# Modulated delta-rule and FIR token mixer followed by softmax attention

A Trainium2 kernel in raw Bass, and a series of changes to it. Each change is traced through the code, then its result is given.

The kernel runs a sequence of `nc.Block()`s over 8 batches of 512 tokens. Each engine has its own program in a block, and most large buffers are rows of `slab` and `hT` that are reused from block to block. Inside a block, semaphores order the engines, and the `link` made by `chain` makes an engine wait for its own last instruction. The attention block is a software pipeline: `stage(k, r, ...)` prepares batch k+2, finds row maxima for batch k+1 and finishes batch k, with three rotating `qstack`, `kstack` and `vaug` buffers; stages -2, -1, 6 and 7 stand outside a `Fori` of two trips of three stages. Rows 0:96 of `kstack` hold bf16 pieces of the keys, and rows 96:98 hold ones that `scoresT` multiplies with the last two rows of `qstack`.

## The inputs

The reference program's inputs, by name, type and shape:

~~~text
L0_attn_hidden_states: float32 [8, 512, 128]
L0_attn_Wq: float32 [128, 128]
L0_attn_Wk: float32 [128, 128]
L0_attn_Wv: float32 [128, 128]
L0_attn_Wb: float32 [4, 128]
L0_attn_qconv_w: float32 [128, 4]
L0_attn_kconv_w: float32 [128, 4]
L0_attn_vconv_w: float32 [128, 4]
L0_attn_fir_short_w: float32 [4, 32, 3]
L0_attn_fir_long_w: float32 [4, 32, 63]
L0_attn_gate_w1: float32 [256, 160]
L0_attn_gate_b1: float32 [256]
L0_attn_gate_w2: float32 [16, 256]
L0_attn_log_temp: float32 [4]
L0_attn_base_bias: float32 [4, 4]
L0_attn_floor_raw: float32 [4, 4]
L0_attn_onorm_w: float32 [32]
L0_attn_Wo: float32 [128, 128]
L0_ffn_router_prob: float32 [4, 256, 4]
L0_ffn_norm_w: float32 [128]
L0_ffn_norm_b: float32 [128]
L0_ffn_q_w: float32 [128, 128]
L0_ffn_q_b: float32 [128]
L0_ffn_k_w: float32 [128, 128]
L0_ffn_k_b: float32 [128]
L0_ffn_v_w: float32 [128, 128]
L0_ffn_v_b: float32 [128]
L0_ffn_o_w: float32 [128, 128]
L0_ffn_o_b: float32 [128]
L0_c: float32 [8, 128]
L0_wmod: float32 [128, 768]
~~~

## The kernel

This version passes the check below. Parts that the changes do not touch are left out, as marked.

~~~python
from contextlib import ExitStack
import numpy as np
import concourse.bass as bass
from concourse import mybir
F32 = mybir.dt.float32
BF16 = mybir.dt.bfloat16
ALU = mybir.AluOpType
ACT = mybir.ActivationFunctionType
AX = mybir.AxisListType.X
P = 128
B, T, D = 8, 512, 128
NT = B * T // P
TPB = T // P
H, DH = 4, 32
C = 32
NCH = B * T // C
CPB = T // C
TAPS = 4
SHORT, LONG = 3, 63
WIN = C + LONG - 1
FH, FD = 8, 16
LN_EPS = 1e-5
HID = 256
ROW = 4096
C_IDENT, C_BONES, C_NEGA, C_CAUSAL, C_EYE, C_QUARTER, C_END = 0, 128, 256, 288, 320, 352, 356
# ... lines 26 to 28 left out
    def link(self, ins):
        self.n += 1
        ins.then_inc(self.sem, 1)
        self.engine.wait_ge(self.sem, self.n)
# ... lines 33 to 37 left out
def build(nc, a, out, stop=99):
    with ExitStack() as ctx:
        def sb(name, shape, dt=F32):
            return ctx.enter_context(nc.sbuf_tensor(name, shape, dt))
        def sem(name):
            return ctx.enter_context(nc.semaphore(name))
        psum = ctx.enter_context(nc.psum_tensor("psum", [P, 8, 512], F32))
# ... lines 45 to 61 left out
        order = {}
        def chain(engine, s):
            if s not in order:
                order[s] = [0]
            count = order[s]
            def link(ins):
                count[0] += 1
                ins.then_inc(s, 1)
                engine.wait_ge(s, count[0])
            return link
        v_dram = nc.dram_tensor("v_padded", (B, LONG - 1 + T, D), F32, kind="Internal")
        a_dram = nc.dram_tensor("a_scratch", (NT, P, P), F32, kind="Internal").ap()
        t_dram = nc.dram_tensor("t_scratch", (NT, P, P), F32, kind="Internal").ap()
        h_dram = nc.dram_tensor("h_kept", (P, B, T), F32, kind="Internal").ap()
# ... lines 76 to 91 left out
            def _(sp):
                for g in range(4):
                    sp.dma_start(xN[:, 8 * g:8 * g + 8, :],
                                 a["x"][8 * g:8 * g + 8].rearrange("t p d -> p t d")).then_inc(s_x[g], 16)
            @block.gpsimd
            def _(pool):
                pool.memset(eps[:, 0:1], LN_EPS).then_inc(s_eps, 1)
                pool.memset(eps[:, 1:2], 1e-6).then_inc(s_eps, 1)
                pool.memset(eps[:, 2:3], 1.0).then_inc(s_eps, 1)
# ... lines 101 to 118 left out
            def _(pe):
                pe.wait_ge(s_silu, 1)
                for k in range(2):
                    m = pe.matmul(bank[0][:, k * B:(k + 1) * B], wmodF[:, k, :], cT[:], start=True, stop=True)
                m.then_inc(s_mod, 1)
# ... lines 124 to 161 left out
        with nc.Block() as block:
# ... lines 163 to 183 left out
            def _(act):
# ... lines 185 to 189 left out
                for n, (kind, b) in enumerate(outputs):
                    act.wait_ge(s_pe, n + 1)
                    o, cols = bank[n % 8][:], slice(T * b, T * b + T)
                    if kind == "t":
                        act.activation(hT[:, b, :], o, ACT.Identity,
                                       bias=modF[:, 0, b:b + 1], scale=modF[:, 1, b:b + 1]).then_inc(s_evac, 1)
                    elif kind == "vt":
# ... lines 197 to 208 left out
            def _(dve):
                link = chain(dve, chain_dve)
                for b in range(B):
                    dve.wait_ge(s_tap, 3 * b + 3)
# ... lines 213 to 226 left out
            def _(pool):
                for b in range(B):
                    cols = slice(T * b, T * b + T)
                    pool.wait_ge(s_act2, 3 * b + 3)
                    pool.tensor_tensor(sqk[:, cols], ks[:, cols], ks[:, cols], ALU.mult)
                    pool.tensor_tensor(sqq[:, cols], qs[:, cols], qs[:, cols], ALU.mult)
                    pool.wait_ge(s_bt, b + 1)
                    pool.tensor_tensor(vb[:, cols], vT[:, cols], bt[:, cols], ALU.mult).then_inc(s_pool2, 1)
            @block.sync
            def _(sp):
                for b in range(B):
                    sp.dma_start(v_dram.ap()[b, 0:LONG - 1, :], a["zeros"]).then_inc(s_vout, 16)
                for b in range(B):
                    sp.wait_ge(*evacuations(outputs.index(("vt", b))))
                    sp.dma_start(v_dram.ap()[b, LONG - 1:, :].rearrange("(t p) d -> p t d", p=P), vnat[:, b, :, :]).then_inc(s_vout, 16)
                sp.wait_ge(s_vout, 32 * B)
# ... lines 243 to 249 left out
        X = slab[:, 10, :]
        s_ss, s_ln, s_rs, s_qn, s_knorm, s_kb, s_g, s_ga, s_adma, s_xdma = (
            sem(x) for x in ("s_ss", "s_ln", "s_rs", "s_qn", "s_knorm", "s_kb", "s_g", "s_ga", "s_adma", "s_xdma"))
        TG = 8
        s_hout, s_hin = sem("s_hout"), sem("s_hin")
        with nc.Block() as block:
            @block.tensor
            def _(pe):
# ... lines 258 to 271 left out
                for n in range(2 * B):
# ... lines 273 to 275 left out
                    pe.matmul(bank[n % 4][:], bones, src[:, T * b:T * b + T], start=True, stop=True).then_inc(s_ss, 1)
                    if n >= 8 and n % 4 == 3:
                        products((n - 8) // 4)
                products(2)
                products(3)
            @block.scalar
            def _(act):
                act.preload_act_table_set("natural_log_exp_and_others")
                def exponent(n):
                    b, f = n // 2, (sqk, sqq)[n % 2]
                    act.wait_ge(s_ln, n + 1)
                    act.activation(f[:, T * b:T * b + T], f[:, T * b:T * b + T], ACT.Exp, scale=-0.5).then_inc(s_rs, 1)
                for n in range(2 * B):
                    b, f = n // 2, (sqk, sqq)[n % 2]
                    act.wait_ge(s_ss, n + 1)
                    act.activation(f[:, T * b:T * b + T], bank[n % 4][:], ACT.Ln, bias=eps_l2).then_inc(s_ln, 1)
                    if n:
                        exponent(n - 1)
                exponent(2 * B - 1)
            @block.gpsimd
            def _(pool):
                for b in range(B):
                    cols = slice(T * b, T * b + T)
                    pool.wait_ge(s_rs, 2 * b + 2)
                    pool.tensor_tensor(sqq[:, cols], qs[:, cols], sqq[:, cols], ALU.mult).then_inc(s_qn, 1)
# ... lines 301 to 320 left out
            def _(sp):
                sp.dma_start(h_dram, hT[:]).then_inc(s_hout, 16)
                for g in range(NT // TG):
                    sp.wait_ge(s_ga, H * (g + 1))
                    sp.dma_start(a_dram[TG * g:TG * g + TG].rearrange("t p x -> p t x"),
                                 slab[:, 0, TG * P * g:TG * P * g + TG * P].rearrange("p (t x) -> p t x", x=P)).then_inc(s_adma, 16)
                    sp.wait_ge(s_adma, 16 * (g + 1))
                    sp.dma_start(X[4 * TG * g:4 * TG * (g + 1), :],
                                 a_dram[TG * g:TG * g + TG].rearrange("t (c j) x -> (t c) (j x)", c=4)).then_inc(s_xdma, 16)
                sp.wait_ge(s_xdma, 16 * (NT // TG))
                sp.wait_ge(s_hout, 16)
        X4 = X.rearrange("p (j h i) -> p j h i", h=H, i=C)
        s_xd, s_xp, s_tdma, s_ttdma = sem("s_xd"), sem("s_xp"), sem("s_tdma"), sem("s_ttdma")
        HD = 3
        MAXW = max(m * (C - 1 - m) for m in range(C))
# ... lines 336 to 338 left out
        WC = 2 * CPB
        FIR = 2 * (B // 2)
# ... lines 341 to 344 left out
        def invert(engine, s, h0, h1):
            link = chain(engine, s)
            nh = h1 - h0
            tmp = scratch[:, MAXW * h0:MAXW * h1]
# ... lines 349 to 357 left out
        with nc.Block() as block:
            @block.vector
            def _(dve):
                invert(dve, chain_dve, 0, HD).then_inc(s_xd, 1)
            @block.gpsimd
            def _(pool):
                invert(pool, chain_pool, HD, H).then_inc(s_xp, 1)
            @block.tensor
            def _(pe):
# ... lines 367 to 388 left out
            def _(act):
                for n, (src, b) in enumerate(copies):
                    act.wait_ge(s_xpose, n + 1)
                    tiles = slice(TPB * b, TPB * b + TPB)
                    dst = {"vb": vk[:, tiles, :, 0, :], "kn": ak[:, tiles, :, 1, :], "kb": vk[:, tiles, :, 1, :]}[src]
                    act.activation(dst, bank[6 + n % 2][:].rearrange("p (t h d) -> p t h d", h=H, d=DH), ACT.Copy).then_inc(s_xevac, 1)
                for p in range(B // 2):
                    act.wait_ge(s_fpe, 2 * p + 2)
                    for k in range(2):
                        act.activation(fo[:, 16 * k:16 * k + 16, WC * p:WC * p + WC],
                                       bank[2 * (p % 2) + k][:].rearrange("p (g c) -> p g c", c=WC), ACT.Copy).then_inc(s_fev, 1)
# ... lines 400 to 423 left out
        N = slab[:, 10, :].rearrange("p (c d) -> p c d", d=DH)
        NG = NT // 2
        ak_spread = [hT[:].rearrange("p b t -> p (b t)")[:, 2048 * k:2048 * k + 2048].rearrange(
            "p (n c x) -> p n c x", c=4, x=C) for k in range(2)]
        u_spread = [scratch[:, 1024 * k:1024 * k + 1024].rearrange("p (n c x) -> p n c x", c=4, x=DH) for k in range(2)]
# ... lines 429 to 435 left out
        with nc.Block() as block:
# ... lines 437 to 475 left out
            def _(act):
                def gathered(quad):
                    act.wait_ge(s_pb, 2 * quad + 2)
                    chunks = slice(16 * quad, 16 * quad + 16)
                    act.activation(au[:, chunks, :], bank[4 + quad % 2][:].rearrange("p (c i) -> p c i", i=C), ACT.Copy)
                    act.activation(N[:, chunks, :], bank[6 + quad % 2][:].rearrange("p (c i) -> p c i", i=C), ACT.Copy).then_inc(s_ea, 1)
                for g in range(NG):
                    act.wait_ge(s_u, g + 1)
                    act.activation(uw[:, 2 * g:2 * g + 2].rearrange("p t h k d -> p (t h k d)"), bank[g % 2][:], ACT.Copy).then_inc(s_uw, 1)
                    if g >= 3 and g % 2:
                        gathered((g - 3) // 2)
                gathered(NG // 2 - 1)
            @block.gpsimd
            def _(pool):
                for g in range(1, NG, 2):
                    if g >= 2:
                        pool.wait_ge(s_pb, g - 1)
                    spread_ak(pool, g).then_inc(s_akp, 1)
            @block.vector
            def _(dve):
# ... lines 496 to 504 left out
                for g in range(NG):
# ... lines 506 to 509 left out
                    if g >= 1:
                        subtract(g - 1)
                        if g % 2 and g + 1 < NG:
                            spread_ak(dve, g + 1).then_inc(s_akd, 1)
                subtract(NG - 1)
# ... lines 515 to 540 left out
            def _(dve):
                for c in range(1, CPB - 1):
                    for half in range(2):
                        dve.wait_ge(s_r, 2 * (c - 1) + half + 1)
                        bs = slice(4 * half, 4 * half + 4)
                        dve.tensor_tensor(Nb[:, bs, c, :], Nb[:, bs, c, :],
                                          bank[half][:, 0:4 * DH].rearrange("p (b d) -> p b d", d=DH), ALU.add).then_inc(s_s, 1)
                for b in range(B):
                    dve.wait_ge(s_o, b + 1)
                    cols = slice(T * b + C, T * b + T)
                    dve.tensor_tensor(slab[:, 4, cols], slab[:, 4, cols], bank[2 + b % 4][:, C:], ALU.add).then_inc(s_oe, 1)
# ... lines 552 to 556 left out
        with nc.Block() as block:
# ... lines 558 to 561 left out
            def _(sp):
                sp.dma_start(hT[:], h_dram).then_inc(s_hin, 16)
                for n in (6, 7):
                    evacuated(sp, n)
                for b in range(B):
                    sp.dma_start(v_c[CPB * b:CPB * b + CPB, :],
                                 v_dram.ap()[b, LONG - 1:, :].rearrange("(c j) d -> c (j d)", j=C)).then_inc(s_vc, 16)
                sp.wait_ge(s_vc, 16 * B)
                sp.wait_ge(s_hin, 16)
            @block.gpsimd
            def _(pool):
                pool.dma_start(fsw[:], a["fsw"]).then_inc(s_fw, 16)
            @block.tensor
            def _(pe):
                for n, (kind, g) in enumerate(jobs):
                    o = bank[n % 8]
                    if n >= 8:
                        evacuated(pe, n - 8)
                    if kind == "short" and g == 0:
                        pe.wait_ge(s_sf, 1)
                    for i in range(4):
# ... lines 583 to 605 left out
            def _(act):
                evacuate(act, lambda d, s: act.activation(d, s, ACT.Copy), 0, s_ca, range(len(jobs)))
            @block.vector
            def _(dve):
                evacuate(dve, dve.tensor_copy, 1, s_cd, range(0, 8))
                link = chain(dve, chain_dve)
                r, v = (x.rearrange("p (b t) -> p b t", t=T) for x in (short_f, vT))
                dve.wait_ge(s_fw, 16)
                link(dve.tensor_scalar(r, v, fsw[:, 2:3], None, ALU.mult))
                link(dve.scalar_tensor_tensor(r[:, :, 1:], v[:, :, :T - 1], fsw[:, 1:2], r[:, :, 1:], ALU.mult, ALU.add))
                dve.scalar_tensor_tensor(r[:, :, 2:], v[:, :, :T - 2], fsw[:, 0:1], r[:, :, 2:], ALU.mult, ALU.add).then_inc(s_sf, 1)
                evacuate(dve, dve.tensor_copy, 1, s_cd, range(8, len(jobs)))
        if stop == 8:
            return dump(nc, sem, out, slab, [3, 1, 9, 4])
        paths = [short_c, long_c, delta_c, v_c]
        NP_ = len(paths)
        K16 = H * NP_
        st = slab[:, 10, 0:1024].rearrange("p (j w h k) -> p j w h k", w=NP_, h=H, k=2)
        sums = slab[:, 10, 1024:1536].rearrange("p (w n) -> p w n", w=NP_)
        sqs = slab[:, 10, 1536:2048].rearrange("p (w n) -> p w n", w=NP_)
        m2 = slab[:, 10, 2048:2560].rearrange("p (w n) -> p w n", w=NP_)
        stT = slab[:, 2, 0:1024]
        small = slab[:, 10, 2560:4096]
        w1T, w2T = small[:, 0:HID], small[:, 256:320].rearrange("p (m k) -> p m k", m=2)
        b1 = small[:, 320:322]
        tb = small[:, 322:418].rearrange("p (n k) -> p n k", k=K16)
        fl = small[:, 418:434]
        flt = small[:, 434:450]
        w1s = slab[:, 2, 1024:2048].rearrange("p (i m) -> p i m", i=4)
        s_sqr, s_red, s_gw, s_st, s_stp, s_sta, s_std, s_tmp, s_tv = (
            sem(x) for x in ("s_sqr", "s_red", "s_gw", "s_st", "s_stp", "s_sta", "s_std", "s_tmp", "s_tv"))
        with nc.Block() as block:
            @block.sync
            def _(sp):
                for dst, name in ((w1T, "w1T"), (w2T, "w2T"), (b1, "b1"), (w1s, "w1s")):
                    sp.dma_start(dst, a[name]).then_inc(s_gw, 16)
                sp.dma_start(tb[:, 0:2, :], a["temp_bias"].partition_broadcast(P)).then_inc(s_gw, 16)
                sp.dma_start(fl, a["floor"].partition_broadcast(P)).then_inc(s_gw, 16)
                sp.wait_ge(s_gw, 96)
            @block.scalar
            def _(act):
                act.preload_act_table_set("natural_log_exp_and_others")
                link = chain(act, chain_act)
                for w in range(NP_):
                    act.activation(slab[:, 5 + w, :], paths[w], ACT.Square).then_inc(s_sqr, 1)
                act.wait_ge(s_gw, 96)
                link(act.activation(tb[:, 2, :], tb[:, 0, :], ACT.Abs))
                link(act.activation(tb[:, 3, :], tb[:, 2, :], ACT.Exp, scale=-1.0))
                act.activation(tb[:, 4, :], tb[:, 3, :], ACT.Ln, bias=one1).then_inc(s_tmp, 1)
                act.activation(flt, fl, ACT.Exp, scale=-1.0).then_inc(s_tmp, 1)
                act.wait_ge(s_stp, 1)
                act.activation(stT[:, 0:512], bank[0][:], ACT.Copy).then_inc(s_sta, 1)
            @block.vector
            def _(dve):
                link = chain(dve, chain_dve)
                for w in range(NP_):
                    dve.tensor_reduce(sums[:, w, :], paths[w].rearrange("p (n d) -> p n d", d=DH), AX, ALU.add).then_inc(s_red, 1)
                    dve.wait_ge(s_sqr, w + 1)
                    dve.tensor_reduce(sqs[:, w, :], slab[:, 5 + w, :].rearrange("p (n d) -> p n d", d=DH), AX, ALU.add).then_inc(s_red, 1)
                dve.wait_ge(s_red, 2 * NP_)
                for w in range(NP_):
                    i = dve.tensor_scalar(st[:, :, w, :, 0], sums[:, w, :].rearrange("p (j h) -> p j h", h=H), 1.0 / DH, None, ALU.mult)
                link(i)
                for w in range(NP_):
                    i = dve.tensor_tensor(m2[:, w, :].rearrange("p (j h) -> p j h", h=H), st[:, :, w, :, 0], st[:, :, w, :, 0], ALU.mult)
                link(i)
                for w in range(NP_):
                    i = dve.scalar_tensor_tensor(st[:, :, w, :, 1], sqs[:, w, :].rearrange("p (j h) -> p j h", h=H), 1.0 / DH,
                                                 m2[:, w, :].rearrange("p (j h) -> p j h", h=H), ALU.mult, ALU.subtract)
                i.then_inc(s_st, 1)
                dve.wait_ge(s_tmp, 2)
                link(dve.tensor_scalar(tb[:, 5, :], tb[:, 0, :], 0.0, 1e-4, ALU.max, ALU.add))
                link(dve.tensor_tensor(tb[:, 2, :], tb[:, 5, :], tb[:, 4, :], ALU.add))
                link(dve.reciprocal(tb[:, 3, :], tb[:, 2, :]))
                link(dve.tensor_scalar(flt, flt, 1.0, None, ALU.add))
                link(dve.reciprocal(fl, flt))
                link(dve.tensor_scalar(fl, fl, 0.05, None, ALU.mult))
                dve.wait_ge(s_stp, 2)
                dve.tensor_copy(stT[:, 512:1024], bank[1][:]).then_inc(s_std, 1)
            @block.tensor
            def _(pe):
                pe.wait_ge(s_st, 1)
                for k in range(2):
                    for i in range(4):
                        g = 4 * k + i
                        m = pe.transpose(bank[k][:, P * i:P * i + P], slab[:, 10, P * g:P * g + P], ident)
                    m.then_inc(s_stp, 1)
        hm = slab[:, 6:8, 0:2048].rearrange("p n (m t) -> p n m t", m=4)
        lT = slab[:, 8, 1024:2048]
        hc = hT[:].rearrange("p b (c j) -> p (b c) j", j=C)
        probs = slab[:, 7, 2048:2560].rearrange("p (n w) -> p n w", w=NP_)
        s_hm, s_gel, s_lg, s_lt, s_ltt = (sem(x) for x in ("s_hm", "s_gel", "s_lg", "s_lt", "s_ltt"))
        with nc.Block() as block:
# ... lines 699 to 730 left out
            def _(act):
                for g in range(8):
                    for k in range(2):
                        n = 2 * g + k
                        act.wait_ge(s_hm, n + 1)
                        if g >= 2:
                            act.wait_ge(s_lg, g - 1)
                        act.activation(hm[:, g % 2, k, :], bank[n % 4][:], ACT.Gelu, bias=b1[:, k:k + 1]).then_inc(s_gel, 1)
            @block.vector
            def _(dve):
                link = chain(dve, chain_dve)
                for G in range(2):
                    dve.wait_ge(s_lg, 4 * G + 4)
                    dve.tensor_copy(lT[:, 512 * G:512 * G + 512], bank[4 + G][:]).then_inc(s_lt, 1)
                logit = slab[:, 8, 0:512].rearrange("p (G q i k) -> p G q i k", G=2, q=4, i=4)
                for G in range(2):
                    dve.wait_ge(s_ltt, G + 1)
                    o = bank[6 + G][:].rearrange("p (i q k) -> p q i k", i=4, q=4)
                    for q in range(4):
                        m = dve.tensor_tensor(logit[:, G, q], o[:, q, :, 0:K16], bc(tb[:, 1, :], 1, 4), ALU.add)
                link(m)
                flat = slab[:, 8, 0:512].rearrange("p (j k) -> p j k", k=K16)
                link(dve.tensor_tensor(flat, flat, bc(tb[:, 3, :], 1, C), ALU.mult))
        w2 = slab[:, 8, 3072:3584].rearrange("p (k d) -> p k d", k=4)
        wmod2 = slab[:, 7, 3584:3968]
        free = hT[:].rearrange("p b t -> p (b t)")
        cols = free[:, 3072:3078]
        vbR = free[:, 3200:3200 + D]
# ... lines 759 to 772 left out
        qstack = [half(5 + k, 0) for k in range(3)]
        kstack = [half(5 + k, 1) for k in range(3)]
        vaug = [slab[:, 8, 1024 * k:1024 * k + 1024].rearrange("p (t h d) -> p t h d", t=TPB, h=FH) for k in range(3)]
        oc = [slab[:, 2, T * k:T * k + T] for k in range(2)]
# ... lines 777 to 805 left out
        JQ = 4
        with nc.Block() as block:
            @block.sync
            def _(sp):
                sp.dma_start(woT, a["woT"]).then_inc(s_wo, 16)
                sp.dma_start(onorm, a["onorm"]).then_inc(s_wo, 16)
                sp.dma_start(wga, a["wga"]).then_inc(s_wo, 16)
                sp.dma_start(wmod2, a["wmod2"]).then_inc(s_wo, 16)
                sp.dma_start(x1, a["x"].rearrange("t p d -> p t d")).then_inc(s_xagain, 16)
                sp.dma_start(w2, a["w2"]).then_inc(s_w2, 16)
                sp.dma_start(cols[:, 0:4], a["cols"]).then_inc(s_w2, 16)
                sp.dma_start(vbR, a["v_b"].partition_broadcast(P)).then_inc(s_w2, 16)
                sp.dma_start(obR, a["obR"].partition_broadcast(P)).then_inc(s_w2, 16)
                sp.wait_ge(s_w2, 64)
# ... lines 820 to 850 left out
            def _(act):
                act.preload_act_table_set("natural_log_exp_and_others")
                act.wait_ge(s_mx, 1)
                act.activation(e, e, ACT.Exp).then_inc(s_ex, 1)
                for b in range(B):
# ... lines 856 to 859 left out
                    act.activation(gtmp[:, b, :], o[:, 2, :], ACT.Copy).then_inc(s_me2, 1)
                link = chain(act, chain_act)
                for q in range(JQ):
                    part = slice(1024 * q, 1024 * q + 1024)
# ... lines 864 to 874 left out
            def _(pool):
                pool.tensor_copy(crep, bc(cT[:], 2, P)).then_inc(s_crep, 1)
                pool.wait_ge(s_pr, 1)
                for q in range(JQ):
                    link = chain(pool, chain_pool)
                    part, n = slice(1024 * q, 1024 * q + 1024), slice(32 * q, 32 * q + 32)
                    v3 = lambda t: t[:, part].rearrange("p (n d) -> p n d", d=DH)
                    pool.tensor_tensor(v3(delta_c), v3(delta_c), bc(probs[:, n, 2], 2, DH), ALU.mult).then_inc(s_vp, 1)
                    pool.tensor_tensor(v3(v_c), v3(v_c), bc(probs[:, n, 3], 2, DH), ALU.mult).then_inc(s_vp, 1)
                pool.tensor_copy(identb[:], ident)
                for k in (1, 2):
                    pool.memset(vaug[k][:, :, :, FD:FD + 1], 1.0)
                    pool.memset(vaug[k][:, :, :, FD + 1:], 0.0)
            @block.vector
            def _(dve):
                link = chain(dve, chain_dve)
                logit = slab[:, 8, 0:512].rearrange("p (n w) -> p n w", w=NP_)
                link(dve.tensor_reduce(gt[:, 0, :], logit, AX, ALU.max))
# ... lines 893 to 940 left out
                gate_sign(dve, link, modR[:, :, 2, :], gtmp, gtmp2)
                def aggregate(b):
                    dve.wait_ge(s_x1, b + 1)
                    for t in range(TPB * b, TPB * b + TPB):
                        i = dve.bn_aggr(mvx[:, t, :], stx[:, t, :])
                    return i
                dve.wait_ge(s_xagain, 16)
                for b in range(B):
                    dve.wait_ge(s_wp, b + 1)
                    tiles = slice(TPB * b, TPB * b + TPB)
                    link(dve.tensor_tensor(x1[:, tiles, :], x1[:, tiles, :], bank[b % 4][:].rearrange("p (t d) -> p t d", d=D),
                                           ALU.add))
                    for t in range(TPB * b, TPB * b + TPB):
                        i = dve.bn_stats(stx[:, t, :], x1[:, t, :])
                    i.then_inc(s_x1, 1)
                    if b:
                        aggregate(b - 1)
                link(aggregate(B - 1))
        if stop == 11:
            return dump(nc, sem, out, slab, [0, 5, 1, 7])
        lnx = slab[:, 10, 3136:3136 + NT]
        rx = slab[:, 10, 3168:3168 + NT]
        s_lnx, s_rx = sem("s_lnx"), sem("s_rx")
        scale = float(D) ** -0.5
        with nc.Block() as block:
            @block.gpsimd
            def _(pool):
                link = chain(pool, chain_pool)
                link(pool.memset(kstack[0][96:98, 5:, :], 1.0))
                pool.memset(xnT[0], 0.0)
                pool.memset(vaug[0][:, :, :, FD:FD + 1], 1.0)
                pool.memset(vaug[0][:, :, :, FD + 1:], 0.0).then_inc(s_me2, 1)
                pool.wait_ge(s_me2, B + 1)
            @block.scalar
            def _(act):
                act.preload_act_table_set("natural_log_exp_and_others")
                act.activation(lnx, mvx[:, :, 1], ACT.Ln, bias=eps_ln).then_inc(s_lnx, 1)
                act.wait_ge(s_lnx, 1)
                act.activation(rx, lnx, ACT.Exp, scale=-0.5).then_inc(s_rx, 1)
                act.wait_ge(s_rx, 1)
            @block.vector
            def _(dve):
                link = chain(dve, chain_dve)
                dve.memset(kstack[0][96:98, 0:5, :], 1.0)
                link(dve.tensor_scalar(cols[:, 4:5], cols[:, 2:3], scale, None, ALU.mult))
        QP = (0, 0, 1, 1, 0, 2)
        KP = (0, 1, 0, 1, 2, 0)
        part_dram = nc.dram_tensor("qk_parts", (2, FH, FD, 3, T), BF16, kind="Internal").ap()
        m_dram = nc.dram_tensor("neg_max", (64, P), BF16, kind="Internal").ap()
        names = ("f_v1 f_r1 f_xh f_h2 f_v2 f_r2 f_xn f_tT f_xnT f_q f_qf f_k f_kf f_v f_V f_split f_spq f_spk f_stack "
                 "f_s1 f_max f_mm f_mT f_mr f_mw f_mq f_sT f_exp f_pv f_oc f_oT f_rc f_at f_aT f_attT f_op f_t1 f_y "
                 "f_out f_store f_ln f_ob f_st2 f_st3 f_rcy f_mh").split()
        s = {n: sem(n) for n in names}
        def attention(engine, stage):
            for k in (-2, -1):
                stage(k, k % 3, k + 2 < B, k + 1 >= 0, k >= 0)
            with engine.Fori(0, 2) as trip:
                for r in range(3):
                    stage(trip * 3 + r, r, True, True, True)
            for k in (6, 7):
                stage(k, k % 3, False, k + 1 < B, True)
        with nc.Block() as block:
            @block.sync
            def _(sp):
                def stage(k, r, do_a, do_m, do_b):
                    if do_a:
                        b, rb = k + 2, (r + 2) % 3
                        for n, (parts, stack, which, written) in enumerate(((qparts, qstack[rb], QP, "f_spq"),
                                                                            (kparts, kstack[rb], KP, "f_spk"))):
                            sp.wait_ge(s["f_split"], 2 * b + n + 1)
                            sp.dma_start(part_dram[n].rearrange("h d n t -> (h d) n t"), parts).then_inc(s[written], 16)
                            sp.wait_ge(s[written], 16 * b + 16)
# ... lines 1013 to 1032 left out
            def _(pe):
# ... lines 1034 to 1036 left out
                def stage(k, r, do_a, do_m, do_b):
# ... lines 1038 to 1040 left out
                    def pass1(n0, n1):
                        for n in range(n0, n1):
                            h, t = n // TPB, n % TPB
                            if n == 0:
                                pe.wait_ge(s["f_stack"], 192 * m_ + 192)
                            if not (n < 2 and isinstance(k, int) and k == -1):
                                pe.wait_ge(s["f_max"], 32 * m_ + n - 1)
                            pe.matmul(bank[n % 2][:], qstack[rm][0:96, h, P * t:P * t + P], kstack[rm][0:96, h, :],
                                      start=True, stop=True).then_inc(s["f_s1"], 1)
                    def scoresT(u, pr):
# ... lines 1051 to 1056 left out
                        for i in range(2):
                            h = 4 * g + 2 * pr + i
                            m = pe.matmul(bank[2 + 2 * pr + i][:], kstack[rb][0:98, h, P * kt:P * kt + P],
                                          qstack[rb][0:98, h, :], start=True, stop=True)
                        m.then_inc(s["f_sT"], 1)
                    def pv(u):
                        g, kt = u // 4, u % 4
                        if u == 0:
                            pe.wait_ge(s["f_V"], b_ + 1)
                        if kt == 0 and g == 1:
                            pe.wait_ge(s["f_oc"], 2 * b_ + 1)
                        pe.wait_ge(s["f_exp"], 16 * b_ + 2 * u + 2)
# ... lines 1069 to 1105 left out
                    for u in range(8):
                        for pr in range(2):
                            if do_m:
                                pass1(*share(2 * u + pr))
                            if do_b:
                                scoresT(u, pr)
                        if do_b and u:
                            pv(u - 1)
                        if do_a and u == 1:
                            xtrans()
                        if do_a and u in (2, 3, 4):
                            proj(u - 2)
                        if do_b and u == 6:
                            if do_a:
                                pe.wait_ge(s["f_V"], a_ + 1)
                            otrans(0)
                    if do_b:
                        pv(7)
                    if do_b:
                        pe.wait_ge(s["f_at"], 2 * b_ + 1)
                        otrans(1)
                    if do_m:
                        pass1(30, 32)
                    if do_b:
                        atrans()
                    if do_m:
                        pe.wait_ge(s["f_mm"], m_ + 1)
                        pe.transpose(obank[0:32, 0:64].bitcast(BF16), mm[:, 0:32], identb[:])
                        pe.transpose(obank[32:64, 0:64].bitcast(BF16), mm[:, 32:64], identb[:]).then_inc(s["f_mT"], 1)
                    if do_b:
                        oproj()
                    if do_m:
                        pe.wait_ge(s["f_mr"], m_ + 1)
                    if do_b:
                        pe.wait_ge(s["f_rcy"], b_ + 1)
                    elif do_a and do_m:
                        pe.wait_ge(s["f_V"], a_ + 1)
                attention(pe, stage)
            @block.scalar
            def _(act):
                misc, obank = bank[7], bank[6]
                def stage(k, r, do_a, do_m, do_b):
                    a_, m_, b_ = k + 2, k + 1, k
                    static = isinstance(k, int)
                    def rstd():
                        act.wait_ge(s["f_v2"], a_ + 1)
                        act.activation(rr[:, 0, :], mv3[:, :, 1], ACT.Ln, bias=eps_ln).then_inc(s["f_ln"], 1)
                        act.wait_ge(s["f_ln"], a_ + 1)
                        act.activation(rr[:, 1, :], rr[:, 0, :], ACT.Exp, scale=-0.5).then_inc(s["f_r2"], 1)
                    def exps(u):
                        for pr in range(2):
                            n = 2 * u + pr
                            act.wait_ge(s["f_sT"], 16 * b_ + n + 1)
                            if u >= 2:
                                act.wait_ge(s["f_pv"], 8 * b_ + u - 1)
                            src = wide[pr]
                            act.activation(pT[:, 4 * (u % 2) + 2 * pr:4 * (u % 2) + 2 * pr + 2, :], src, ACT.Exp).then_inc(s["f_exp"], 1)
                    def xevac():
                        act.wait_ge(s["f_tT"], a_ + 1)
                        for t in range(TPB):
                            w = D >> t
                            i = act.activation(xnT[0][0:w, P * t:P * t + P], misc[0:w, P * t:P * t + P], ACT.Identity,
                                               bias=cols[0:w, 1:2], scale=cols[0:w, 0:1])
                        i.then_inc(s["f_xnT"], 1)
                    def qkevac(kind):
                        if kind == 0:
                            act.wait_ge(s["f_q"], a_ + 1)
                            if not (static and k == -2):
                                act.wait_ge(s["f_split"], 2 * a_)
                            act.activation(qf, misc[:], ACT.Identity, bias=cols[:, 4:5], scale=scale).then_inc(s["f_qf"], 1)
                        else:
# ... lines 1177 to 1181 left out
                    for u in range(8):
                        if do_b:
                            exps(u)
                            if u == 4:
                                ocevac(0)
                        if do_a and u == 0:
                            rstd()
                        if do_a and u == 1:
                            xevac()
                        if do_a and u in (2, 3):
                            qkevac(u - 2)
                    if do_b:
# ... lines 1194 to 1196 left out
                    if do_m:
                        act.wait_ge(s["f_mT"], m_ + 1)
                        if not (static and k == -1):
                            act.wait_ge(s["f_mw"], 16 * m_)
                        act.activation(mT, obank[0:64, 0:64].bitcast(BF16), ACT.Copy).then_inc(s["f_mr"], 1)
                attention(act, stage)
            @block.gpsimd
            def _(pool):
# ... lines 1205 to 1207 left out
                    return t[:, bass.ds(b, 1), i, :].rearrange("p o d -> p (o d)")
                def stage(k, r, do_a, do_m, do_b):
                    a_, b_ = k + 2, k
                    static = isinstance(k, int)
                    h2 = h2buf[(r + 2) % 3]
                    link = lambda i, n: (i.then_inc(s["f_ob"], 1), pool.wait_ge(s["f_ob"], 9 * a_ + n))
                    if do_a:
                        v = lambda t: t.rearrange("p (t d) -> p t d", d=D)
                        pool.wait_ge(s["f_xh"], a_ + 1)
                        link(pool.tensor_tensor(v(xh2), v(xh2), bc(batch(modR, a_, 1), 1, TPB), ALU.mult), 1)
                        pool.tensor_tensor(v(h2), v(xh2), bc(batch(modR, a_, 0), 1, TPB), ALU.add).then_inc(s["f_h2"], 1)
                    if do_b:
                        if not do_a:
                            pool.wait_ge(s["f_y"], b_)
                        pool.tensor_tensor(t1, h2buf[r], obR, ALU.add).then_inc(s["f_t1"], 1)
                    round_ = lambda dst, src: pool.tensor_tensor(dst, src, one1.broadcast_to([P, T]), ALU.mult)
                    if do_a:
                        for n, (src, parts, ready, written) in enumerate(((qf, qparts, "f_qf", "f_spq"), (kf, kparts, "f_kf", "f_spk"))):
                            pool.wait_ge(s[ready], a_ + 1)
                            if not (static and k == -2):
                                pool.wait_ge(s[written], 16 * a_)
                            o = 1 + 4 * n
                            link(round_(parts[:, 0, :], src), o + 1)
                            link(pool.tensor_tensor(res, src, parts[:, 0, :], ALU.subtract), o + 2)
                            link(round_(parts[:, 1, :], res), o + 3)
                            link(pool.tensor_tensor(res, res, parts[:, 1, :], ALU.subtract), o + 4)
                            round_(parts[:, 2, :], res).then_inc(s["f_split"], 1)
                    if static and k == -1:
                        pool.wait_ge(s["f_split"], 2 * a_ + 2)
                        links = chain(pool, chain_pool)
                        for n in (1, 2):
                            links(pool.memset(kstack[n][96:98, :, :], 1.0))
                attention(pool, stage)
            @block.vector
            def _(dve):
                misc = bank[7]
                def batch(t, b):
                    if isinstance(b, int):
                        return t[:, TPB * b:TPB * b + TPB, :]
                    return t[:, bass.ds(b * TPB, TPB), :]
                def gb(b):
                    if isinstance(b, int):
                        return modR[:, b, 2, :]
                    return modR[:, bass.ds(b, 1), 2, :].rearrange("p o d -> p (o d)")
                def stage(k, r, do_a, do_m, do_b):
                    a_, m_, b_ = k + 2, k + 1, k
                    static = isinstance(k, int)
                    h2 = h2buf[(r + 2) % 3]
                    def maxima(n0, n1):
                        for n in range(n0, n1):
                            dve.wait_ge(s["f_s1"], 32 * m_ + n + 1)
                            dve.tensor_reduce(mx[:, n:n + 1], bank[n % 2][:], AX, ALU.max).then_inc(s["f_max"], 1)
                    def statistics(src, st, mv, name, tag, between):
                        for t in range(TPB):
                            i = dve.bn_stats(st[:, t, :], src(t))
                        i.then_inc(s[tag], 1)
                        dve.wait_ge(s[tag], a_ + 1)
                        between()
                        for t in range(TPB):
                            i = dve.bn_aggr(mv[:, t, :], st[:, t, :])
                        i.then_inc(s[name], 1)
                    def x1tile(t):
                        if static:
                            return x1[:, TPB * a_ + t, :]
                        return x1[:, bass.ds(a_ * TPB + t, 1), :].rearrange("p o d -> p (o d)")
# ... lines 1273 to 1276 left out
                    def column(x, t):
                        if static:
                            return x[:, TPB * a_ + t:TPB * a_ + t + 1]
                        return x[:, bass.ds(a_ * TPB + t, 1)]
# ... lines 1281 to 1303 left out
                    for u in range(8):
                        if do_m:
                            maxima((30 * u) // 8 + (u == 1 and do_a), (30 * (u + 1)) // 8)
                        if do_a and u == 0:
                            dve.wait_ge(s["f_h2"], a_ + 1)
                            tile = lambda t: h2[:, P * t:P * t + P]
                            statistics(tile, st3, mv3, "f_v2", "f_st3", lambda: do_m and maxima(3, 4))
                            dve.wait_ge(s["f_r2"], a_ + 1)
                            normed(xn2, tile, lambda t: mv3[:, t, 0:1], lambda t: rr[:, 1, t:t + 1], "f_xn")
                        if do_a and u == 5:
                            dve.wait_ge(s["f_v"], a_ + 1)
                            dst = vaug[(r + 2) % 3][:, :, :, 0:FD]
                            dve.tensor_tensor(dst, misc[:].rearrange("p (t h d) -> p t h d", t=TPB, h=FH),
                                              bc(vbR.rearrange("p (h d) -> p h d", h=FH), 1, TPB), ALU.add).then_inc(s["f_V"], 1)
                        if do_b and u == 7:
                            onorm_(0)
                    if do_b:
                        onorm_(1)
                    if do_m:
                        maxima(30, 32)
                        dve.wait_ge(s["f_max"], 32 * m_ + 32)
                        if not (static and k == -1):
                            dve.wait_ge(s["f_mT"], m_)
                        dve.tensor_scalar(mm[:, 0:32], mx, -1.0, None, ALU.mult).then_inc(s["f_mh"], 1)
# ... lines 1328 to 1341 left out
        def _(sp):
            for i, k in enumerate(which):
                sp.dma_start(out[i], slab[:, k, :]).then_inc(s, 16)
            sp.wait_ge(s, 16 * len(which))
def arrange(inputs):
# ... lines 1347 to 1383 left out
    d["onorm"] = np.tile(f["attn_onorm_w"], H).reshape(D, 1)
# ... lines 1385 to 1394 left out
def kernel(**inputs):
# ... lines 1396 to 1401 left out
    a = {k: nc.dram_tensor(k, v.shape, _mybir.dt.from_np(v.dtype), kind="ExternalInput").ap() for k, v in arrays.items()}
    out = nc.dram_tensor("out", (NT, P, D), F32, kind="ExternalOutput").ap()
# ... lines 1404 to 1407 left out
~~~

## The check

Each version is built for the chip and then run in the instruction-level simulator with its race detector on. The run must end, and the outputs must be finite and agree with the reference within bounds. A version can fail by a data race (a PSUM bank conflict among them), a semaphore race, a deadlock, NaN or inf, wrong values, a read of memory that it has not written, or a refusal by the build. The simulator fills memory that was never written with NaN and refuses most reads of bytes that still belong to an earlier tile.

## Change 1, to the kernel above

~~~diff
--- before.py
+++ after.py
@@ -981,7 +981,8 @@
             @block.vector
             def _(dve):
                 link = chain(dve, chain_dve)
-                dve.memset(kstack[0][96:98, 0:5, :], 1.0)
+                for k in range(3):
+                    dve.memset(kstack[k][96:98, :, :], 1.0)
                 link(dve.tensor_scalar(cols[:, 4:5], cols[:, 2:3], scale, None, ALU.mult))
         QP = (0, 0, 1, 1, 0, 2)
         KP = (0, 1, 0, 1, 2, 0)
~~~

The vector engine's memset of part of `kstack[0]` becomes a loop setting rows 96:98 of all three `kstack` buffers, with the gpsimd memsets kept. Two things are to be checked: whether rows 96:98 of `kstack[1]` and `kstack[2]` hold nothing still needed at that point, and whether the vector and gpsimd writes to `kstack[0][96:98, 5:, :]` are ordered or touch disjoint bytes.

`kstack[1]` and `kstack[2]` come from `half(6, 1)` and `half(7, 1)`. Row 7 of `slab` also carries `probs` and `wmod2`, which belong to the block before: gpsimd multiplies by `probs` there, and `wmod2` is loaded there. Blocks join the engines, since `act.activation(lnx, mvx[:, :, 1], ACT.Ln, bias=eps_ln)` reads what the vector engine's `aggregate` wrote one block earlier and has no wait of its own. These tenants are finished with.

For `kstack[0]`, gpsimd's `5:` covers heads 5, 6 and 7, which is 3 × 512 = 1536 elements in each of partitions 96 and 97. The loop's first pass covers all 8 heads, 4096 elements, so those 1536 now have two writers in one block. gpsimd's `link` increments and waits on `chain_pool` for gpsimd alone, and the vector program reaches its first memset without any wait.

The two writes are unordered. Both store 1.0, so a chip would hold the right bytes in either order, but the race detector refuses the pair.

Verdict: it fails with a data race.

Result: the version failed with a data race.

~~~text
RaceCondition: Single-core race (core 0)
WRITE(slab) without proper synchronization with prior op WRITE(slab) which is Pool instruction #125, but this WRITE is only synchronized with Pool instructions through #124.
Prior Instruction I-5711 :  PL Memset out=[dt.bfloat16@slab_set+8698368:[[90112, 2], [1, 1536]]] mode=Const constant=16256  update:S[chain_pool]++1
Current Instruction I-5726 : DVE Memset out=[dt.bfloat16@slab_set+8695808:[[90112, 2], [1, 4096]]] mode=Const constant=16256 
~~~

## Change 2, to the kernel above

~~~diff
--- before.py
+++ after.py
@@ -965,8 +965,6 @@
         with nc.Block() as block:
             @block.gpsimd
             def _(pool):
-                link = chain(pool, chain_pool)
-                link(pool.memset(kstack[0][96:98, 5:, :], 1.0))
                 pool.memset(xnT[0], 0.0)
                 pool.memset(vaug[0][:, :, :, FD:FD + 1], 1.0)
                 pool.memset(vaug[0][:, :, :, FD + 1:], 0.0).then_inc(s_me2, 1)
@@ -981,7 +979,8 @@
             @block.vector
             def _(dve):
                 link = chain(dve, chain_dve)
-                dve.memset(kstack[0][96:98, 0:5, :], 1.0)
+                for k in range(3):
+                    dve.memset(kstack[k][96:98, :, :], 1.0)
                 link(dve.tensor_scalar(cols[:, 4:5], cols[:, 2:3], scale, None, ALU.mult))
         QP = (0, 0, 1, 1, 0, 2)
         KP = (0, 1, 0, 1, 2, 0)
@@ -1144,6 +1143,7 @@
             @block.scalar
             def _(act):
                 misc, obank = bank[7], bank[6]
+                act.preload_act_table_set("natural_log_exp_and_others")
                 def stage(k, r, do_a, do_m, do_b):
                     a_, m_, b_ = k + 2, k + 1, k
                     static = isinstance(k, int)
~~~

Rows 96:98 of all three `kstack` buffers are now set on the vector engine, the gpsimd memset of `kstack[0]` goes, and the attention block gains an activation-table preload. Two things are to be checked: whether rows 96:98 of `kstack[1]` and `kstack[2]` are free when the vector engine writes them, and whether the preloaded set holds every function that block's scalar stages use.

`kstack[2]` shares row 7 of `slab` with `probs` and `wmod2`, whose printed uses are in the block before. `kstack[1]` lies in row 6, where the earlier tenants printed, the squares at `slab[:, 5 + w, :]` and `hm`, were used in blocks before that one. Blocks join the engines: `act` reads `mvx` for `lnx` without a wait, one block after the vector engine wrote it. In the writing block, gpsimd touches `xnT[0]` and `vaug[0]`, and `act` writes `lnx` and `rx` in row 10, so rows 96:98 have one writer. The linked `tensor_scalar` comes after the three memsets on the same engine, so `link` covers all three memsets. In stage -1 gpsimd stores 1.0 again in `kstack[1]` and `kstack[2]`, a block later. `chain` counts increments and waits together in `order`, so one link fewer lowers both.

The printed attention activations are Ln, Exp, Identity and Copy. `natural_log_exp_and_others` holds both exp and ln, and copy and identity are in every set. The preload stands before `stage`, carries no increment and writes no tile.

Verdict: it passes the check.

Result: the version passed the check.

## Change 3, on top of change 2

~~~diff
--- before.py
+++ after.py
@@ -1143,7 +1143,6 @@
             @block.scalar
             def _(act):
                 misc, obank = bank[7], bank[6]
-                act.preload_act_table_set("natural_log_exp_and_others")
                 def stage(k, r, do_a, do_m, do_b):
                     a_, m_, b_ = k + 2, k + 1, k
                     static = isinstance(k, int)
@@ -1232,11 +1231,6 @@
                             link(round_(parts[:, 1, :], res), o + 3)
                             link(pool.tensor_tensor(res, res, parts[:, 1, :], ALU.subtract), o + 4)
                             round_(parts[:, 2, :], res).then_inc(s["f_split"], 1)
-                    if static and k == -1:
-                        pool.wait_ge(s["f_split"], 2 * a_ + 2)
-                        links = chain(pool, chain_pool)
-                        for n in (1, 2):
-                            links(pool.memset(kstack[n][96:98, :, :], 1.0))
                 attention(pool, stage)
             @block.vector
             def _(dve):
~~~

The attention block loses its activation-table preload and the gpsimd memsets of `kstack[1]` and `kstack[2]` with their `f_split` wait. Two things are to be checked: whether the scalar engine has the right table at each activation in `attention` without the preload, and whether the ones the vector engine wrote earlier in rows 96:98 of `kstack[1]` and `kstack[2]` survive until `scoresT` reads them.

The block before attention has `act.preload_act_table_set("natural_log_exp_and_others")`, then an Ln and an Exp. The printed activations in `attention` are Ln and Exp in `rstd`, Exp in `exps`, Identity in `xevac` and `qkevac`, and Copy into `mT`. That set holds exp and ln, and the cheap functions are in every set, so the active table already serves them.

The vector engine sets the ones before the block boundary. `f_stack` rises by 192 per batch, which fits 12 DMAs of 16: six `QP` and six `KP` pieces of `FD` = 16 rows, filling rows 0:96, the rows `pass1` reads. In the version it starts from, gpsimd wrote the ones once, in stage -1, and they served batches 1, 4, 7 and 2, 5. Stages -2 and -1 run `stage` with r = 1 and 2, doing work that the `Fori` stages repeat with the same r, so the earlier ones meet no new writer.

The dropped wait changes no count: `f_split` still gains two per batch, and `f_ob` nine.

Verdict: it passes the check.

Result: the version passed the check.
